# A change to a kernel

A Trainium2 kernel in raw Bass. Each change is traced through the code before it is run; then its result is given, and at the end why.

## The inputs

From the reference program:

~~~python
kernel_name = 'mk_conv_preact_d4_conv_nchw1024_r2_3c9fa2'
~~~

The reference program's inputs, by name, type and shape:

~~~text
x: float32 [8, 512, 32, 32]
L0_conv_conv_w: float32 [512, 537]
L0_conv_conv_b: float32 [512]
L1_conv_in_proj_w: float32 [1536, 512]
L1_conv_in_proj_b: float32 [1536]
L1_conv_dw_w: float32 [512, 1, 3]
L1_conv_dw_b: float32 [512]
L1_conv_dbc_w: float32 [34, 512]
L1_conv_dbc_b: float32 [34]
L1_conv_A_log: float32 [2, 8]
L1_conv_Dparam: float32 [2]
L1_conv_mobius: float32 [2, 4]
L1_conv_out_proj_w: float32 [512, 512]
L1_conv_out_proj_b: float32 [512]
L2_conv_weight: float32 [512, 512]
L2_conv_bias: float32 [512, 1]
L3_conv_weight: float32 [512, 512]
L3_conv_bias: float32 [512, 1]
~~~

## The kernel

This version passes the check below. Parts that the changes do not touch are left out, as marked.

~~~python
from contextlib import ExitStack
import numpy as np
import concourse.bass as bass
from concourse import mybir
F32, F16, I32 = mybir.dt.float32, mybir.dt.float16, mybir.dt.int32
ALU, ACT, AX = mybir.AluOpType, mybir.ActivationFunctionType, mybir.AxisListType
P = 128
B, C, H, W = 8, 512, 32, 32
N = H * W
KC = C // P
HALF = 512
NT = N // P
S, HEADS = 8, 2
DH = C // HEADS
J = 1 + 2 * S
ROW = DH + J
# ... lines 17 to 26 left out
def constants():
    v = np.arange(P)
    parts = {}
    parts["ident"] = np.eye(P)
    parts["upto"] = v[:, None] <= v[None, :]
    parts["after"] = v[:, None] > v[None, :]
    same8 = (v[:, None] // T8) == (v[None, :] // T8)
    parts["same8"] = same8
    parts["after8"] = same8 & (v[:, None] > v[None, :])
    parts["group_mean"] = ((v[:, None] // 16) == (v[None, :] // 16)) / 16.0
    parts["ones"] = np.ones((P, P))
    blocks = [(s, size) for size in (128, 64, 32, 16) for s in range(0, P, size)]
    left, right = np.zeros((P, HEADS, G)), np.zeros((P, HEADS, G))
    keep = np.ones((P, HEADS))
    for h in range(HEADS):
        groups = [g for g in range(G) if g != FAR_GROUP[h]]
        for g, (s, size) in zip(groups, blocks):
            left[s:s + size // 2, h, g] = 1
            right[s + size // 2:s + size, h, g] = 1
        left[:, h, FAR_GROUP[h]] = right[:, h, FAR_GROUP[h]] = 1
        keep[FAR_GROUP[h] * S:(FAR_GROUP[h] + 1) * S, h] = 0
    parts["left"], parts["right"] = left, right
    parts["off_left"], parts["off_right"] = BIG * (1 - left), BIG * (1 - right)
    parts["keep"] = keep
    parts["within8"] = (v[:, None] % T8) <= np.arange(T8)[None, :]
    parts["eq8"] = (v[:, None] % T8) == np.arange(T8)[None, :]
    parts["block16"] = (v[:, None] // T8) == np.arange(P // T8)[None, :]
    n = np.arange(N).reshape(NT, P).T
    y, x = n // W, n % W
    inside = np.zeros((P, NT, 5, 5))
    for r in range(5):
        for c in range(5):
            inside[:, :, r, c] = ((y + r - 2 >= 0) & (y + r - 2 < H) & (x + c - 2 >= 0) & (x + c - 2 < W))
    parts["inside"] = inside
# ... lines 61 to 66 stand in the diff
        a = np.asarray(a, np.float32).reshape(P, -1)
        at[name] = (pos, a.shape[1])
        pos += a.shape[1]
        cols.append(a)
    return at, np.concatenate(cols, axis=1)
def build(nc, d):
    at, packed = constants()
    with ExitStack() as ctx:
        def sb(name, shape, dt=F32):
            return ctx.enter_context(nc.sbuf_tensor(name, shape, dt))
        def sem(name):
            return ctx.enter_context(nc.semaphore(name))
        w_hi = {"L0": sb("w0_hi", [P, KC, C], F16), "in": sb("win_hi", [P, KC, 3 * C], F16),
                "L2": sb("w2_hi", [P, KC, C], F16), "L3": sb("w3_hi", [P, KC, C], F16)}
        w_lo = {"L0": sb("w0_lo", [P, KC, C], F16), "in": sb("win_lo", [P, KC, 3 * C], F16),
                "L2": sb("w2_lo", [P, KC, C], F16), "L3": sb("w3_lo", [P, KC, C], F16)}
        w_corr = sb("w_corr", [P, C], F16)
        w_out = sb("w_out", [P, KC, C])
        w_dbc = sb("w_dbc", [P, KC, HEADS * J])
        cst = sb("cst", [P, packed.shape[1]])
        def const(name):
            o, n = at[name]
            return cst[:, o:o + n]
        ident, upto, after, same8, after8 = map(const, ("ident", "upto", "after", "same8", "after8"))
        X = (sb("x_even", [P, KC, N]), sb("x_odd", [P, KC, N]))
        buf_a = sb("buf_a", [P, KC * N])
        buf_b = sb("buf_b", [P, KC * N + 16])
        gate = sb("gate", [P, KC, N])
        res = sb("res", [P, KC, N])
        rows = sb("rows", [P, HEADS * NT * ROW])
        work = sb("work", [P, 2 * N])
        work2 = sb("work2", [P, 7 * DH])
        scan_tmp = sb("scan_tmp", [P, 2 * NT * T8 * S])
        mv = sb("mv", [P, 2, NT, G])
        mv8 = sb("mv8", [P, NT, T8])
        md8 = sb("md8", [P, NT * T8])[:, :]
        gam = sb("gam", [S, HEADS, NT])
        a_col = sb("a_col", [S, HEADS])
        sm = sb("sm", [P, 8, 16])
        bn = [sb(f"bn{g}", [P, KC, 2, 6]) for g in range(4)]
        st = [sb(f"st{g}", [P, KC, 6]) for g in range(4)]
        shift = sb("shift", [P, 2, KC])
        minus_half = sb("minus_half", [P, 1])[:, :]
# ... lines 110 to 115 stand in the diff
        norm_row = sb("norm_row", [NT, P])[:, :]
        zero_pad = sb("zero_pad", [2, REACH])[:, :]
        def pair(t):
            v = t[:, 0:KC * N].bitcast(F16).rearrange("p (a k n) -> p a k n", a=2, k=KC)
            return v[:, 0], v[:, 1]
        a_hi, a_lo = pair(buf_a)
        b_hi, b_lo = pair(buf_b)
        gn_hi_of = (a_hi, a_hi, b_hi, b_hi)
        gn_lo_of = (a_lo, a_lo, b_lo, b_lo)
        conv_in = buf_b[:, 0:KC * (N + 2)].rearrange("p (b n) -> p b n", b=KC)
        conv_out = res[:, 2:4, :]
        yscan = buf_b[:, 0:KC * N].rearrange("p (h c d) -> p h c d", h=HEADS, c=NT)
        rows4 = rows[:, :].rearrange("p (h t r) -> p h t r", h=HEADS, t=NT)
        ytok = [rows[:, h * NT * ROW:h * NT * ROW + NT * DH].rearrange("p (t d) -> p t d", t=NT)
                for h in range(HEADS)]
        gram = rows[:, 0:NT * PITCH].rearrange("p (t w) -> p t w", t=NT)
        near = rows[:, NT * PITCH:NT * (PITCH + 2 * REACH + 1)].rearrange("p (t j) -> p t j", t=NT)
        near_shifts = bass.AP(near.tensor, near.offset, [list(near.ap[0]), [2 * REACH + 1, NT], [W, 5], [1, 5]])
        factors = rows[:, NT * (PITCH + 2 * REACH + 1):NT * (PITCH + 2 * REACH + 1) + 2 * NT * TAPS] \
            .rearrange("p (a t k) -> p a t k", a=2, t=NT)
        corr_tok = work2[:, 3 * HALF:3 * HALF + NT * TAPS].rearrange("p (t k) -> p t k", t=NT)
        arg8 = scan_tmp[:, 0:NT * T8 * S].rearrange("p (a s) -> p a s", s=S)
        mvc = scan_tmp[:, NT * T8 * S:].rearrange("p (c t s) -> p c t s", c=NT, t=T8)
        corr3 = scan_tmp[:, 0:NT * 96].rearrange("p (t a k) -> p t a k", t=NT, a=3)
        def scratch(z):
            v = X[1 - z][:, :, :].rearrange("p k n -> p (k n)")
            return [v[:, a * N:(a + 1) * N] for a in range(4)]
        mmat = work[:, 0:N]
        diag = work[:, N:2 * N]
        normed = work[:, :].rearrange("p (b n) -> p b n", b=2)
        tmp = work2[:, 0:3 * HALF].rearrange("p (b n) -> p b n", b=3)
        diag_room = scan_tmp[:, NT * 96:NT * 96 + 2 * P].rearrange("p (b n) -> p b n", b=2)
        hst = work2[:, :].rearrange("p (c d) -> p c d", c=7)
        bdbc_sb = sb("bdbc_sb", [P, HEADS * J])
        ps = [ctx.enter_context(nc.psum_tensor(f"bank{i}", [P, HALF], F32)) for i in range(8)]
        gn_ps = [ps[7][:, 2 * KC * g:2 * KC * (g + 1)].rearrange("p (k a) -> p k a", k=KC) for g in range(4)]
        norm_ps = ps[7][0:NT, P:2 * P]
        shift_ps = ps[6]
        gram_bank = (1, 2, 5, 6)
        gram_ps = lambda t: ps[gram_bank[t // 2]][:, (t % 2) * WIN:(t % 2 + 1) * WIN]
        tok_banks = ((4, 5), (6, 3))
        yt_bank = ((5, 6), (3, 4), (3, 3), (4, 4))
        dh_bank = lambda c: (5, 6, 0, 5)[c // 2]
        factor_bank = ((3, 5), (5, 3))
        in_bank = (3, 4, 6, 1, 2, 1, 2, 1, 2, 1, 4, 5, 6, 3, 2, 1, 4, 5) + (2, 1) * 3
        out_bank = (0, 1, 2, 5, 6, 0, 3, 4)
        l2_bank = (3, 4, 0, 1, 2, 5, 3, 4)
        l0_bank = (0, 1, 2, 5, 3, 4, 0, 1)
        l3_bank = (2, 5, 3, 4, 0, 1, 2, 5)
# ... lines 165 to 170 stand in the diff
        WI = {"L0": 0, "in": 1, "L2": 2, "L3": 3}
        names = """w_in_L0 w_in_in w_in_L2 w_in_L3 w_hi_L0 w_hi_in w_hi_L2 w_hi_L3 w_lo_L0 w_lo_in w_lo_rest
            w_sc_in w_max w_maxc w_maxt w_maxr w_maxb w_scl w_corrz mob_in par_in rest_in cst_in score_out score_in0 score_in1
            p_abcd p_sqrt p_count p_zero p_score p_rank a_in a_exp x_in x_out early_in
            pad_zero pad_out gram_mm gram_d norm_t norm_max norm_pow norm_row norm_out norm_in norm_m gram_ev gram_pad
            gram_out0 gram_out1 gram_out2 gram_out3 gram_in corr_msk corr_t corr_cp corr_lo
# ... lines 177 to 183 stand in the diff
                   gram_mm=NT, gram_d=NT, norm_t=1, norm_max=2, norm_pow=2, norm_row=1, norm_out=16, norm_in=16, norm_m=2, gram_ev=NT,
                   gram_pad=5, gram_out0=16, gram_out1=16, gram_out2=16, gram_out3=16, gram_in=16 * NT, corr_msk=1, corr_t=2, corr_cp=2, corr_lo=2,
                   l0_done=8, l0_evac=8, l0_add_pool=4, l0_add_dve=4, in_done=24, in_evac=24, out_done=8, out_evac=8, out_add=8,
                   l2_done=8, l2_add=8, l3_done=8, l3_add=8,
                   conv_pad=1, conv_mac=3 * KC, conv_act=KC, tok_mm=KC, tok_ev=KC, dbc_mm=1, sp_z=2,
                   sp_dve=10, sp_act=2, row_ready=1, scattered0=16 * NT, scattered1=16 * NT, scanrows0=16, scanrows1=16,
# ... lines 190 to 196 stand in the diff
                    f"gn_bias{g}": 1, f"gn_hi{g}": KC, f"gn_norm{g}": KC, f"gn_split{g}": KC}
        CMP_STEPS = 3 + 2 * NT - 1 + 1
        SCORES = 5 + 2 * 14
        def wait(eng, name, m, n):
            if n:
                eng.wait_ge(s[name], m * per[name] + n)
        def images(eng, image):
            image(0, 0)
            with eng.Fori(0, (B - 2) // 2) as j:
                image(2 * j + 1, 1)
                image(2 * j + 2, 0)
            image(B - 1, 1, True)
        def l0_added(eng, m, u):
            wait(eng, "l0_add_pool", m, (u + 2) // 2)
            wait(eng, "l0_add_dve", m, (u + 1) // 2)
        def half_of(u):
            o, half = divmod(u, 2)
            return o, slice(half * HALF, (half + 1) * HALF)
        def out_unit_of(u):
            half, o = divmod(u, KC)
            return o, slice(half * HALF, (half + 1) * HALF)
        def in_unit_at(q):
            part, u = divmod(q, 8)
            return (part,) + half_of(u)
        def is_first(m):
# ... lines 222 to 234 left out
        cmp_room = flat(gate)[:, 6 * C:6 * C + N // 2]
        score_col = md8[:, 0:HEADS * NT]
        counts = sm[:, 0:3, :]
        mob = sb("mob", [P, 40])
        rank_sum = sb("rank_sum", [P, HEADS * NT])
        wmax = sb("wmax", [P, 17])
        @block.sync
        def _(eng):
# ... lines 243 to 246 left out
            for k in range(KC):
                eng.dma_start(X[0][:, k, :], d["x"][0, k * P:(k + 1) * P, :]).then_inc(s["x_in"], 16)
# ... lines 249 to 254 left out
            eng.dma_start(bass.AP(d_norm.tensor, d_norm.offset, [[N + REACH, 2], [1, REACH]]), zero_pad).then_inc(s["pad_out"], 16)
# ... lines 256 to 258 left out
            def correlation(m):
                wait(eng, "gram_pad", m, 5)
                def band_in(pair):
                    wait(eng, f"gram_out{pair}", m, 16)
                    for t in (2 * pair, 2 * pair + 1):
                        band = bass.AP(d_gram.tensor, d_gram.offset + t * P * PITCH, [[PITCH + 1, P], [W, 5], [1, 5]])
                        eng.dma_start(corr_tok[:, t, :].rearrange("p (r c) -> p r c", r=5), band).then_inc(s["gram_in"], 16)
                def norms_around():
                    wait(eng, "norm_row", m, 1)
                    eng.dma_start(d_norm[0, REACH:REACH + N].rearrange("(t p) -> t p", t=NT), norm_row).then_inc(s["norm_out"], 16)
                    wait(eng, "norm_out", m, 16)
                    around = bass.AP(d_norm.tensor, d_norm.offset, [[1, P], [P, NT], [1, 2 * REACH + 1]])
                    eng.dma_start(near, around).then_inc(s["norm_in"], 16)
                for pair in range(NT // 2):
                    wait(eng, "gram_ev", m, 2 * pair + 2)
                    eng.dma_start(d_gram[2 * pair:2 * pair + 2].rearrange("t p w -> p t w"),
                                  gram[:, 2 * pair:2 * pair + 2, :]).then_inc(s[f"gram_out{pair}"], 16)
                    if pair:
                        band_in(pair - 1)
                if is_first(m):
                    norms_around()
                    band_in(NT // 2 - 1)
                else:
                    band_in(NT // 2 - 1)
                    norms_around()
            def image(m, z, last=False):
                first = is_first(m)
                def early(k):
                    eng.dma_start(normed[:, k % 2, :], d["x"][bass.ds(m + 1, 1), k * P:(k + 1) * P, :].rearrange("a p n -> (a p) n")).then_inc(s["early_in"], 16)
                if not (first or last):
                    wait(eng, "gn_split1", m, KC)
                    early(0)
                    early(1)
                    wait(eng, "gn_raw0", m + 1, 4)
                    early(2)
                    early(3)
# ... lines 295 to 309 stand in the diff
                    eng.dma_start(d["out"][bass.ds(m, 1), k * P:(k + 1) * P, :].rearrange("a p n -> (a p) n"), X[z][:, k, :]).then_inc(s["x_out"], 16)
            correlation(0)
            eng.wait_ge(s["p_score"], SCORES)
            for h in range(HEADS):
                eng.dma_start(d_score[h], score_col[:, NT * h:NT * h + NT]).then_inc(s["score_out"], 16)
            eng.wait_ge(s["score_out"], 16 * HEADS)
            for h in range(HEADS):
                eng.dma_start(score_rows[h], d_score[h].rearrange("p q -> (p q)").unsqueeze(0).broadcast_to([P, N])).then_inc(s[f"score_in{h}"], 16)
            eng.wait_ge(s["w_lo_L0"], KC + 1)
            weights("L2")
            weights("L3")
            images(eng, image)
            eng.wait_ge(s["x_out"], B * per["x_out"])
        @block.gpsimd
        def _(eng):
            eng.memset(corr_stage, 0.0).then_inc(s["w_corrz"], 1)
            eng.memset(zero_pad, 0.0).then_inc(s["pad_zero"], 1)
            eng.memset(minus_half, -0.5).then_inc(s["half_in"], 1)
            eng.wait_ge(s["half_in"], 1)
            def rstd(m, g):
                wait(eng, f"gn_var{g}", m, 3)
                eng.tensor_tensor(st[g][:, :, 4], st[g][:, :, 3], minus_half.broadcast_to([P, KC]), ALU.pow).then_inc(s[f"gn_rstd{g}"], 1)
            def chunk_rstd(m, g, k):
                wait(eng, f"gn_var{g}", m, 4 * k + 3)
                eng.tensor_tensor(st[g][:, k:k + 1, 4], st[g][:, k:k + 1, 3], minus_half, ALU.pow).then_inc(s[f"gn_rstd{g}"], 1)
            def pads(m):
                eng.memset(gram[:, :, 0:2], 0.0).then_inc(s["gram_pad"], 1)
                eng.memset(gram[:, :, 2 + WIN:PITCH], 0.0).then_inc(s["gram_pad"], 1)
                eng.memset(gram[:, 0, 2:2 + 64], 0.0).then_inc(s["gram_pad"], 1)
                eng.memset(gram[:, NT - 1, 2 + WIN - 64:2 + WIN], 0.0).then_inc(s["gram_pad"], 1)
                eng.memset(corr3[:, :, :, TAPS:], 0.0).then_inc(s["gram_pad"], 1)
            def norms(m):
                for half in range(2):
                    wait(eng, "norm_max", m, half + 1)
                    c = slice(half * NT // 2, (half + 1) * NT // 2)
                    eng.tensor_tensor(square[:, 1, c], square[:, 0, c], minus_half.broadcast_to([P, NT // 2]), ALU.pow).then_inc(s["norm_pow"], 1)
            def l0_add(m, z, u):
                o, c = half_of(u)
                wait(eng, "l0_evac", m, u + 1)
                eng.tensor_tensor(X[z][:, o, c], X[z][:, o, c], tmp[:, u % 3, :], ALU.add).then_inc(s["l0_add_pool"], 1)
# ... lines 350 to 355 stand in the diff
                    eng.wait_ge(s["w_lo_in"], KC)
                else:
                    wait(eng, "l3_done", m - 1, 8)
                eng.nop(nofuse=True)
                eng.memset(conv_in[:, :, 0:N + 2:N + 1], 0.0).then_inc(s["conv_pad"], 1)
                l0_added(eng, m, 7)
                eng.nop(nofuse=True)
                eng.memset(hst, 0.0).then_inc(s["h_zero"], 1)
                wait(eng, "row_ready", m, 1)
                wait(eng, "tok_ev", m, KC)
                eng.nop(nofuse=True)
                for h in range(HEADS):
                    if h and not (first or last):
                        rstd(m + 1, 0)
                    if first:
                        eng.wait_ge(s["p_rank"], h + 1)
                        eng.nop(nofuse=True)
# ... lines 373 to 378 stand in the diff
                    eng.tensor_tensor(diag.rearrange("p (c b t) -> p c b t", c=NT, t=T8),
# ... lines 380 to 396 stand in the diff
                    wait(eng, "yt_mm", m, 2 * KC)
                    eng.nop(nofuse=True)
                    pads(m + 1)
                    rstd(m, 2)
                    norms(m + 1)
                    rstd(m, 3)
                    l0_adds(m + 1, 1 - z)
                    rstd(m + 1, 1)
                else:
                    for g in (2, 3):
                        for k in range(KC):
                            chunk_rstd(m, g, k)
            rstd(0, 0)
            pads(0)
            norms(0)
            def in_low(n):
                k, v = wchunks["in"][n]
                eng.wait_ge(s["w_hi_in"], n + 1)
                eng.tensor_tensor(w_lo["in"][:, k, :], v, w_hi["in"][:, k, :], ALU.subtract).then_inc(s["w_lo_in"], 1)
            in_low(0)
            l0_add(0, 0, 0)
            in_low(1)
            l0_add(0, 0, 2)
            in_low(2)
            l0_add(0, 0, 4)
# ... lines 422 to 426 left out
        def _(eng):
# ... lines 428 to 432 left out
                eng.dma_start(par[:, col:col + n], d[name]).then_inc(s["par_in"], 16)
            eng.dma_start(par[:, TAP:TAP + 3 * KC], d["taps"]).then_inc(s["par_in"], 16)
            eng.dma_start(bdbc_sb[:, :], d["bdbc"].broadcast_to([P, HEADS * J])).then_inc(s["par_in"], 16)
            eng.dma_start(mob[:, 24:40], d["alog"].broadcast_to([P, 16])).then_inc(s["a_in"], 16)
            eng.dma_start(par[:, 56:58], d["dpar"].broadcast_to([P, 2])).then_inc(s["a_in"], 16)
            for h in range(HEADS):
                eng.dma_start(a_col[:, h:h + 1], d["alog_col"][h]).then_inc(s["a_in"], 16)
            eng.wait_ge(s["p_abcd"], 3)
            act(mob[:, 20:22], mob[:, 18:20], ACT.Sqrt).then_inc(s["p_sqrt"], 1)
            scale = lambda name: par[:, SCL + WI[name]:SCL + WI[name] + 1]
            def l0_weights():
                eng.wait_ge(s["w_scl"], 4)
                for k, v in wchunks["L0"]:
                    act(w_hi["L0"][:, k, :], v, ACT.Copy, scale=scale("L0")).then_inc(s["w_hi_L0"], 1)
                for t in range(NT):
                    a, z = (64 if t == 0 else 0), (WIN - 64 if t == NT - 1 else WIN)
                    wait(eng, "gram_mm", 0, (t | 1) + 1)
                    act(gram[:, t, 2 + a:2 + z], gram_ps(t)[:, a:z], ACT.Copy).then_inc(s["gram_ev"], 1)
                for r in range(3):
                    act(w_corr[32 * r:32 * r + 32, :], corr_stage[32 * r:32 * r + 32, :], ACT.Copy, scale=par[32 * r:32 * r + 32, SCL:SCL + 1]).then_inc(s["w_hi_L0"], 1)
            def inv(name):
                return par[:, INV + WI[name]:INV + WI[name] + 1]
            def normalize(m, g, k, x, by_chunk=False):
                if k == 0 or by_chunk:
                    wait(eng, f"gn_bias{g}", m, k + 1 if by_chunk else 1)
# ... lines 458 to 465 stand in the diff
                act(normed[:, k % 2, :], x[:, k, :], ACT.Identity, bias=st[g][:, k, 5:6], scale=st[g][:, k, 4:5]).then_inc(s[f"gn_norm{g}"], 1)
            def in_weights(n):
                eng.wait_ge(s["w_scl"], 8)
                k, v = wchunks["in"][n]
                act(v, v, ACT.Copy, scale=scale("in")).then_inc(s["w_sc_in"], 1)
                eng.wait_ge(s["w_sc_in"], n + 1)
                act(w_hi["in"][:, k, :], v, ACT.Copy).then_inc(s["w_hi_in"], 1)
            def rest_weights():
                eng.wait_ge(s["w_scl"], 12)
                for name in ("L2", "L3"):
                    for k, v in wchunks[name]:
                        act(w_hi[name][:, k, :], v, ACT.Copy, scale=scale(name)).then_inc(s["w_hi_" + name], 1)
            def shifts_copy(m, half):
                wait(eng, "corr_t", m, half + 1)
                act(corr[0:96, half * HALF:(half + 1) * HALF], shift_ps[0:96, :], ACT.Copy).then_inc(s["corr_cp"], 1)
            def l0_evac(m, u):
                o, _ = half_of(u)
                wait(eng, "l0_done", m, u + 1)
                if u >= 3:
                    l0_added(eng, m, u - 3)
                act(tmp[:, u % 3, :], ps[l0_bank[u]][:, :], ACT.Relu, bias=par[:, B0 + o:B0 + o + 1], scale=inv("L0")).then_inc(s["l0_evac"], 1)
            def out_evac(m, u):
                o, _ = out_unit_of(u)
                wait(eng, "out_done", m, u + 1)
# ... lines 490 to 492 left out
            def in_evac(m, q):
# ... lines 494 to 501 left out
                if part == 1:
                    wait(eng, "in_evac", m, q + 1)
                    act(dst, dst, ACT.Silu).then_inc(s["silu2"], 1)
# ... lines 505 to 513 left out
            def image(m, z, last=False):
                first = is_first(m)
# ... lines 516 to 521 left out
                def first_tap(k):
                    if first:
# ... lines 524 to 527 left out
                        act(conv_out[:, k % 2, :], conv_in[:, k, 1:N + 1], ACT.Identity, bias=par[:, BCONV + k:BCONV + k + 1],
# ... lines 529 to 553 left out
                if first:
# ... lines 555 to 568 left out
                def scan_factors(h):
                    for half in range(2):
                        wait(eng, "fac_tp", m, 4 * h + half + 1)
                        act(pT[:, half * HALF:(half + 1) * HALF], ps[factor_bank[h][0] + half][:, :], ACT.Copy,
                            scale=const("keep")[:, h:h + 1]).then_inc(s["fac_ptq"], 1)
# ... lines 574 to 576 left out
                def scan_y(h, j):
                    wait(eng, "y_mm", m, 4 * h + j + 1)
                    act(yscan[:, h, 2 * j:2 * j + 2, :], ps[3 + j % 2][:, :].rearrange("p (c d) -> p c d", c=2),
                        ACT.Copy).then_inc(s["y_ev"], 1)
# ... lines 581 to 598 left out
                if first:
# ... lines 600 to 605 left out
                elif not last:
# ... lines 607 to 625 left out
                if not last:
# ... lines 627 to 664 left out
        def _(eng):
# ... lines 666 to 684 left out
            xs, ys = const("grid")[:, 0:NT], const("grid")[:, NT:2 * NT]
# ... lines 686 to 725 left out
            def scales(first, n, rnd, between=None):
# ... lines 727 to 733 left out
                scl = par[:, SCL + first:SCL + first + n].bitcast(I32)
                invs = par[:, INV + first:INV + first + n].bitcast(I32)
                eng.tensor_copy(par[:, SCL + first:SCL + first + n], ps[7][:, 0:n]).then_inc(s["w_scl"], 1)
# ... lines 737 to 799 left out
            def split(m, g, k, last=False):
                wait(eng, f"gn_hi{g}", m, k + 1)
                wait(eng, f"gn_norm{g}", m, k + 1)
                hi, lo = (a_hi, a_lo) if g == 3 and last else (gn_hi_of[g], gn_lo_of[g])
                TT(lo[:, k, :], normed[:, k % 2, :], hi[:, k, :], ALU.subtract).then_inc(s[f"gn_split{g}"], 1)
            def input_stats(m, z):
                wait(eng, "x_in", m, per["x_in"])
# ... lines 807 to 831 left out
            scales(0, 1, 0, lambda: split(0, 0, 0))
            split(0, 0, 1)
            score_step(0)
            score_step(1)
            split(0, 0, 2)
            score_step(2)
            split(0, 0, 3)
# ... lines 839 to 858 left out
            def small_factors():
# ... lines 860 to 865 left out
                for h in range(HEADS):
                    TS(deq8[:, h, :], const("eq8"), par[:, 56 + h:57 + h], None, ALU.mult)
            cmp_row = cmp_room.bitcast(F16).rearrange("p (n t) -> p n t", t=NT)
            def rank_step(h, t):
# ... lines 870 to 893 left out
                if t == NT - 1:
# ... lines 895 to 899 left out
                    eng.tensor_copy(rank[:, h, :], own).then_inc(s["p_rank"], 1)
# ... lines 901 to 914 left out
            def largest(m, half):
                c = slice(half * NT // 2, (half + 1) * NT // 2)
# ... lines 917 to 921 left out
            def corr_factors(m):
                wait(eng, "norm_in", m, 16)
                TT(factors[:, 0].rearrange("p t (r c) -> p t r c", r=5),
                   near_shifts,
                   const("inside").rearrange("p (t r c) -> p t r c", t=NT, r=5), ALU.mult).then_inc(s["norm_m"], 1)
# ... lines 927 to 933 left out
            def corr_low(m, half):
                wait(eng, "corr_cp", m, half + 1)
                c = slice(half * HALF, (half + 1) * HALF)
# ... lines 937 to 965 left out
            def image(m, z, last=False):
                first = is_first(m)
                for k in range(KC):
                    if first and k == 1:
                        rest_scales()
                    if first:
# ... lines 972 to 978 left out
                    if not first:
                        TS(dst, src[:, 1:N + 1], w[1], par[:, BCONV + k:BCONV + k + 1], ALU.mult, ALU.add).then_inc(s["conv_mac"], 1)
                    wait(eng, "conv_mac", m, 3 * k + 1)
                    STT(dst, src[:, 0:N], w[0], dst, ALU.mult, ALU.add).then_inc(s["conv_mac"], 1)
                    wait(eng, "conv_mac", m, 3 * k + 2)
                    STT(dst, src[:, 2:N + 2], w[2], dst, ALU.mult, ALU.add).then_inc(s["conv_mac"], 1)
                if first:
                    ranks(1)
                if not (first or last):
# ... lines 988 to 1020 left out
                if first:
                    ranks(8)
                if not (first or last):
# ... lines 1024 to 1027 left out
                if first:
# ... lines 1029 to 1034 left out
                if not (first or last):
# ... lines 1036 to 1039 left out
                def gated(n, k, half):
                    wait(eng, "yt_mm", m, n + 1)
                    wait(eng, "silu2", m, 8)
                    wait(eng, "in_evac", m, 16 + 2 * k + 2)
                    c = slice(half * HALF, (half + 1) * HALF)
                    TT(gate[:, k, c], ps[yt_bank[k][half]][:, :], gate[:, k, c], ALU.mult).then_inc(s["y_gate"], 1)
                    wait(eng, "y_gate", m, n + 1)
                    TT(gate[:, k, c], gate[:, k, c], res[:, k, c], ALU.add).then_inc(s["y_res"], 1)
# ... lines 1048 to 1051 left out
                if first:
# ... lines 1053 to 1055 left out
                if first:
                    variance(m + 1, 0)
                elif not last:
                    split(m + 1, 0, 0)
                gated(6, 2, 1)
                gated(7, 3, 1)
                if first:
                    bias(m + 1, 0)
                elif not last:
                    split(m + 1, 0, 1)
                if last:
                    last_layers(m, z)
                    return
                for u in range(8):
                    out_unit(m, z, u)
                    if first and 2 < u < 7:
                        split(m + 1, 0, u - 3)
                    if u == 0 and not first:
                        split(m + 1, 0, 2)
                    if u == 2 and not first:
                        split(m + 1, 0, 3)
# ... lines 1077 to 1092 left out
                for k in range(KC):
                    diagonal_of(m + 1, k)
                    gram_evac(m + 1, 4 + k)
                    split(m, 2, k)
# ... lines 1097 to 1117 left out
                split(m, 3, 0)
                split(m, 3, 1)
                l0_unit(m + 1, 1 - z, 0)
                l0_unit(m + 1, 1 - z, 1)
                split(m, 3, 2)
                l0_unit(m + 1, 1 - z, 2)
                split(m, 3, 3)
# ... lines 1125 to 1133 left out
                for u in range(1, 4):
                    add_unit(m, z, u, 3)
                    split(m + 1, 1, u - 1)
                split(m + 1, 1, 3)
                for u in range(4, 8):
                    add_unit(m, z, u, 3)
            def last_layers(m, z):
                for u in range(8):
                    if u == 7:
                        split(m, 2, 0)
# ... lines 1144 to 1149 left out
                split(m, 2, 1)
                chunk_bias(m, 2, 3)
                split(m, 2, 2)
                split(m, 2, 3)
                for u in range(8):
# ... lines 1155 to 1160 left out
                    if 5 <= u < 7:
                        split(m, 3, u - 5, True)
                chunk_bias(m, 3, 3)
                split(m, 3, 2, True)
                split(m, 3, 3, True)
# ... lines 1166 to 1170 left out
            def scan_masks(m, h):
# ... lines 1172 to 1175 left out
                left = const("left").rearrange("p (h g) -> p h g", h=HEADS)[:, h]
                right = const("right").rearrange("p (h g) -> p h g", h=HEADS)[:, h]
                TT(mv[:, 0], dtg, left.unsqueeze(1).broadcast_to([P, NT, G]), ALU.mult).then_inc(s["fac_mv"], 1)
                TT(mv[:, 1], dtg, right.unsqueeze(1).broadcast_to([P, NT, G]), ALU.mult).then_inc(s["fac_mv"], 1)
                TT(mv8[:, :, :], dt.unsqueeze(2).broadcast_to([P, NT, T8]),
                   const("within8").unsqueeze(1).broadcast_to([P, NT, T8]), ALU.mult).then_inc(s["fac_mv"], 1)
                TT(mvc[:, :, :, :], cst_c.unsqueeze(2).broadcast_to([P, NT, T8, S]),
                   const("eq8").unsqueeze(1).unsqueeze(3).broadcast_to([P, NT, T8, S]), ALU.mult).then_inc(s["fac_mv"], 1)
            def scan_factors(m, h, z):
# ... lines 1185 to 1188 left out
                wait(eng, "dh_mm", m, 4 * h)
# ... lines 1190 to 1202 left out
                for half in range(2):
                    c = slice(4 * half, 4 * half + 4)
# ... lines 1205 to 1215 left out
                TT(m8, m8, const("within8").unsqueeze(1).broadcast_to([P, NT, T8]), ALU.mult).then_inc(s["fac_8"], 1)
                wait(eng, "fac_8", m, 5 * h + 4)
                TT(m8, m8, deq8[:, h, :].unsqueeze(1).broadcast_to([P, NT, T8]), ALU.add).then_inc(s["fac_8"], 1)
            def scan_states(m, h):
                far = FAR_GROUP[h] * S
                hp = slice(far, far + S)
                if h == 0:
                    wait(eng, "h_zero", m, 1)
                else:
                    wait(eng, "y_mm", m, 4 * h)
                for c in range(NT - 1):
                    wait(eng, "dh_mm", m, 4 * h + c // 2 + 1)
# ... lines 1228 to 1236 left out
                for half in range(2):
                    wait(eng, "mm_m", m, 2 * h + half + 1)
                    c = slice(half * HALF, (half + 1) * HALF)
# ... lines 1240 to 1269 left out
            split(0, 1, 0)
            maxima("L3", [v for _, v in wchunks["L3"]][0:2], 13)
            split(0, 1, 1)
            maxima("L3", [v for _, v in wchunks["L3"]][2:4], 15)
            split(0, 1, 2)
            split(0, 1, 3)
            images(eng, image)
        @block.tensor
        def _(eng):
# ... lines 1279 to 1281 left out
            def exchange(rnd, n):
# ... lines 1283 to 1285 left out
                mm(ps[7][:, 0:n], const("ones")[0:n, :], par[0:n, WMAX:WMAX + n], True, True).then_inc(s["w_maxb"], 1)
            def gn_sum(m, g):
                wait(eng, f"gn_stat{g}", m, per[f"gn_stat{g}"])
                mm(gn_ps[g], const("group_mean"), st[g][:, :, 0:2], True, True).then_inc(s[f"gn_sum{g}"], 1)
            def chunk_sum(m, g, k):
# ... lines 1291 to 1293 left out
                mm(gn_ps[g][:, k, :], const("group_mean"), st[g][:, k, 0:2], True, True).then_inc(s[f"gn_sum{g}"], 1)
            def passes(wname, col, g, k, c, bank, start, stop, last=False):
                oc = slice(col * P, (col + 1) * P)
                his, los = (a_hi, a_lo) if g == 3 and last else (gn_hi_of[g], gn_lo_of[g])
# ... lines 1298 to 1301 left out
            def gram_of(m, between=None):
                if is_first(m):
                    for k in range(KC):
                        wait(eng, "gn_split0", m, k + 1)
                        for t in range(NT):
                            a, z = (64 if t == 0 else 0), (WIN - 64 if t == NT - 1 else WIN)
                            tok, win = slice(t * P, (t + 1) * P), slice(t * P - 64 + a, t * P - 64 + z)
# ... lines 1309 to 1314 left out
                for t in range(NT):
                    a, z = (64 if t == 0 else 0), (WIN - 64 if t == NT - 1 else WIN)
                    tok, win = slice(t * P, (t + 1) * P), slice(t * P - 64 + a, t * P - 64 + z)
# ... lines 1318 to 1345 left out
            def layer(m, stage, bank_ready, after_second=None, after_fifth=None, last=False):
                banks = (l2_bank, l3_bank)[stage - 2]
                for k in range(KC):
                    wait(eng, f"gn_split{stage}", m, k + 1)
                    for u in range(4):
# ... lines 1351 to 1353 left out
                        ins = passes(f"L{stage}", o, stage, k, c, banks[u], k == 0, k == KC - 1, last)
                        if k == KC - 1:
                            ins.then_inc(s[f"l{stage}_done"], 1)
                    if last and k == 0:
# ... lines 1358 to 1360 left out
                for u in range(4, 8):
                    o, c = half_of(u)
                    bank_ready(u)
                    for k in range(KC):
                        ins = passes(f"L{stage}", o, stage, k, c, banks[u], k == 0, k == KC - 1, last)
# ... lines 1366 to 1368 left out
                    if last and stage == 2:
                        if 4 <= u < 7:
                            chunk_sum(m, 3, u - 4)
            def image(m, z, last=False):
                first = is_first(m)
                pfac, qfac, pT, qT = scratch(z)
                def in_step(q, k):
                    part, o, c = in_unit_at(q)
                    if k == 0:
                        if q < 5 and q != 2 and not first:
# ... lines 1379 to 1383 left out
                    if q == 0:
                        wait(eng, "gn_split1", m, k + 1)
                        if first:
# ... lines 1387 to 1397 left out
                def tokens(k):
                    wait(eng, "conv_act", m, k + 1)
                    if first and k == 0:
                        eng.wait_ge(s["rest_in"], 32)
                    if k == 0:
                        wait(eng, "in_evac", m, 2)
                        if not first:
# ... lines 1405 to 1420 left out
                if first:
# ... lines 1422 to 1430 left out
                if not (first or last):
                    gn_sum(m + 1, 0)
                filler(4)
                def scan_sums(h):
# ... lines 1435 to 1438 left out
                    offl = const("off_left").rearrange("p (h g) -> p h g", h=HEADS)[:, h].unsqueeze(1).broadcast_to([P, NT, G])
                    offr = const("off_right").rearrange("p (h g) -> p h g", h=HEADS)[:, h].unsqueeze(1).broadcast_to([P, NT, G])
# ... lines 1441 to 1447 left out
                    mm(b7[0:S, 320:328], const("ones")[:, 0:S], r[:, :, DH], True, True).then_inc(s["fac_mm"], 1)
# ... lines 1449 to 1455 left out
                def factor_rows(h, a):
# ... lines 1457 to 1461 left out
                    if h and a == 1:
                        wait(eng, "y_ev", m, 4)
# ... lines 1464 to 1469 left out
                def scan_inner(h):
# ... lines 1471 to 1478 left out
                    for c in range(NT - 1):
# ... lines 1480 to 1485 left out
                        if c % 2 == 1 or c == NT - 2:
                            ins.then_inc(s["dh_mm"], 1)
                def scan_y(h):
                    r = rows4[:, h]
                    for c in range(NT):
                        j = c // 2
                        wait(eng, "m_ev", m, 2 * h + 2)
                        if j >= 2:
                            wait(eng, "y_ev", m, 4 * h + j - 1)
                        out = ps[3 + j % 2][:, (c % 2) * DH:(c % 2 + 1) * DH]
                        ins = mm(out, mmat[:, c * P:(c + 1) * P], r[:, c, 0:DH], True, c == 0)
                        if c > 0:
                            wait(eng, "h_st", m, 7 * h + c)
                            ins = mm(out, qT[:, c * P:(c + 1) * P], hst[:, c - 1, :], False, True)
                        if c % 2 == 1:
                            ins.then_inc(s["y_mm"], 1)
                scan_sums(0)
                piece(6)
                factor_rows(0, 0)
                piece(2)
                factor_rows(0, 1)
                scan_inner(0)
                scan_sums(1)
                filler(1)
                scan_y(0)
                factor_rows(1, 0)
                piece(2)
                factor_rows(1, 1)
                scan_inner(1)
                piece(6)
                scan_y(1)
                def y_chunk(k, half):
                    if k == 0 and half == 0:
# ... lines 1519 to 1525 stand in the diff
                        ins = eng.transpose(ps[yt_bank[k][half]][:, (t % 4) * P:(t % 4 + 1) * P],
                                            ytok[k // 2][:, t, (k % 2) * P:(k % 2 + 1) * P], ident)
                    ins.then_inc(s["yt_mm"], 1)
                def out_part(u, k):
                    o, c = out_unit_of(u)
                    return mm(ps[out_bank[u]][:, :], w_out[:, k, o * P:(o + 1) * P], gate[:, k, c], k == 0, k == KC - 1)
                for k in (0, 1):
                    y_chunk(k, 0)
                    y_chunk(k, 1)
                piece(1)
                wait(eng, "in_evac", m, 23)
                for k in (0, 1):
                    wait(eng, "y_res", m, 2 * k + 1)
                    out_part(0, k)
                    out_part(2, k)
                piece(3)
                out_part(3, 0)
                out_part(3, 1)
                wait(eng, "in_evac", m, 24)
                out_part(1, 0)
                out_part(1, 1)
                y_chunk(2, 0)
                y_chunk(3, 0)
                wait(eng, "y_res", m, 4)
                out_part(4, 0)
                out_part(4, 1)
                if first:
                    gn_sum(m + 1, 0)
                wait(eng, "y_res", m, 5)
                out_part(0, 2)
                out_part(1, 2)
                wait(eng, "y_res", m, 6)
# ... lines 1558 to 1563 left out
                wait(eng, "y_res", m, 7)
                out_part(4, 2)
                wait(eng, "y_res", m, 8)
                out_part(4, 3).then_inc(s["out_done"], 1)
                for u in range(5, 8):
                    if u == 5:
                        wait(eng, "out_evac", m, 1)
                    else:
                        wait(eng, "y_gate", m, u + 1)
# ... lines 1573 to 1575 left out
                    if last:
                        chunk_sum(m, 2, u - 5)
                if not last:
                    wait(eng, "out_evac", m, 5)
                    gram_of(m + 1, lambda: gn_sum(m, 2))
                def l2_bank_ready(u):
                    if u < 3:
                        wait(eng, "out_evac", m, (7, 8, 6)[u])
                    elif u < 6:
                        if not last:
# ... lines 1586 to 1588 left out
                if first:
                    eng.wait_ge(s["w_lo_rest"], 2 * KC)
                layer(m, 2, l2_bank_ready, after_fifth=None if last else lambda: norm_rows(m + 1), last=last)
                if not last:
# ... lines 1593 to 1611 left out
                def l3_bank_ready(u):
                    if last:
# ... lines 1614 to 1618 left out
                layer(m, 3, l3_bank_ready, after_second=None if last else lambda: gn_sum(m + 1, 1), last=last)
# ... lines 1620 to 1650 left out
def kernel(**inputs):
    import concourse.bacc as bacc
    from concourse.bass_utils import run_bass_kernel_spmd as run
    g = {k: np.asarray(v) for k, v in inputs.items()}
# ... lines 1655 to 1658 left out
    arrays = {
        "x": g["x"].reshape(B, C, N),
# ... lines 1661 to 1677 left out
    for name, a in arrays.items():
        feed["in_" + name] = a = np.ascontiguousarray(a)
        d[name] = nc.dram_tensor("in_" + name, a.shape, mybir.dt.from_np(a.dtype), kind="ExternalInput").ap()
    d["out"] = nc.dram_tensor("out_x", (B, C, N), F32, kind="ExternalOutput").ap()
# ... lines 1682 to 1684 left out
~~~

## The check

Each version is built for the chip and then run in the instruction-level simulator with its race detector on. The run must end, and the outputs must be finite and agree with the reference within bounds. A version can fail by a data race, a semaphore race, a deadlock, NaN or inf, wrong values, a read of memory that it has not written, or a refusal by the build. The simulator fills memory that was never written with NaN and refuses most reads of bytes that still belong to an earlier tile.

## Change 1, to the kernel above

~~~diff
--- before.py
+++ after.py
@@ -61,6 +61,7 @@
     step = np.arange(W - 1, dtype=np.float32) / np.float32(W - 1)
     line = np.concatenate([np.float32(-1) * (np.float32(1) - step) + step, [np.float32(1)]]).astype(np.float32)
     parts["grid"] = np.concatenate([line[x], line[y]], axis=1)
+    parts["token"] = np.repeat(n[:, :, None], 2, axis=2).astype(np.int32).view(np.float32)
     at, cols = {}, []
     pos = 0
     for name, a in parts.items():
@@ -110,6 +111,7 @@
         par = sb("par", [P, 64])
         corr = sb("corr", [P, 2 * HALF], F16)
         rank = sb("rank", [P, HEADS, NT], I32)
+        order = sb("order", [P, HEADS, NT, 2], I32)
         deq8 = sb("deq8", [P, HEADS, T8])
         amat = sb("amat", [P, HEADS, S])
         square = sb("square", [P, 2, NT])
@@ -165,6 +167,7 @@
         d_gram = nc.dram_tensor("d_gram", (NT, P, PITCH), F32, kind="Internal").ap()
         d_norm = nc.dram_tensor("d_norm", (1, N + 2 * REACH), F32, kind="Internal").ap()
         d_scan = [nc.dram_tensor(f"d_scan{h}", (N, ROW), F32, kind="Internal").ap() for h in range(HEADS)]
+        d_order = [nc.dram_tensor(f"d_order{h}", (N, 2), I32, kind="Internal").ap() for h in range(HEADS)]
         d_score = [nc.dram_tensor(f"d_score{h}", (P, NT), F32, kind="Internal").ap() for h in range(HEADS)]
         d_y = [nc.dram_tensor(f"d_y{h}", (N, DH), F32, kind="Internal").ap() for h in range(HEADS)]
         B0, BIN, BCONV, BOUT, BL2, BL3, TAP, WMAX, SCL, INV = 0, 4, 16, 20, 24, 28, 32, 44, 48, 52
@@ -177,7 +180,7 @@
             l0_done l0_evac l0_add_pool l0_add_dve in_done in_evac out_done out_evac out_add l2_done l2_add l3_done l3_add
             conv_pad conv_mac conv_act tok_mm tok_ev dbc_mm sp_z sp_dve sp_act row_ready scattered0 scattered1 scanrows0 scanrows1
             fac_mv fac_mm fac_arg fac_exp fac_gam fac_pq fac_8 fac_diag fac_tp fac_ptq mm_m m_ev dh_mm h_zero h_st y_mm y_ev y_out0 y_out1 y_in00 y_in01 y_in10 y_in11
-            yt_mm y_gate y_res silu2 half_in""".split()
+            yt_mm y_gate y_res silu2 half_in order_out order_in""".split()
         gn_names = [f"gn_{what}{g}" for g in range(4) for what in ("raw", "stat", "sum", "var", "rstd", "bias", "hi", "norm", "split")]
         s = {n: sem(n) for n in names + gn_names}
         per = dict(x_in=16 * KC, early_in=16 * KC, x_out=16 * KC,
@@ -190,7 +193,7 @@
                    fac_mv=8, fac_mm=2 * HEADS, fac_arg=3 * HEADS, fac_exp=3 * HEADS, fac_gam=HEADS, fac_pq=3 * HEADS,
                    fac_8=5 * HEADS, fac_diag=HEADS, fac_tp=4 * HEADS, fac_ptq=4 * HEADS, mm_m=2 * HEADS,
                    m_ev=2 * HEADS, dh_mm=4 * HEADS, h_zero=1, h_st=7 * HEADS, y_mm=4 * HEADS, y_ev=4 * HEADS,
-                   y_out0=64, y_out1=64, y_in00=8 * NT, y_in01=8 * NT, y_in10=8 * NT, y_in11=8 * NT, yt_mm=2 * KC, y_gate=2 * KC, y_res=2 * KC, silu2=8)
+                   y_out0=16 * NT, y_out1=16 * NT, y_in00=16, y_in01=16, y_in10=16, y_in11=16, yt_mm=2 * KC, y_gate=2 * KC, y_res=2 * KC, silu2=8)
         for g in range(4):
             offset = 1 if g >= 2 else 0
             per |= {f"gn_raw{g}": 3 * KC, f"gn_stat{g}": 2 + offset, f"gn_sum{g}": 1, f"gn_var{g}": 3 + offset, f"gn_rstd{g}": 1,
@@ -295,15 +298,26 @@
                 for h in range(HEADS):
                     wait(eng, f"scattered{h}", m, 16 * NT)
                     eng.dma_start(rows4[:, h], d_scan[h].rearrange("(c p) r -> p c r", p=P)).then_inc(s[f"scanrows{h}"], 16)
-                for h in range(HEADS):
-                    for j in range(4):
-                        wait(eng, "y_ev", m, 4 * h + j + 1)
-                        eng.dma_start(d_y[h].rearrange("(c p) r -> p c r", p=P)[:, 2 * j:2 * j + 2, :],
-                                      yscan[:, h, 2 * j:2 * j + 2, :]).then_inc(s[f"y_out{h}"], 16)
+                if first:
+                    eng.wait_ge(s["order_out"], 16 * NT * HEADS)
+                    for h in range(HEADS):
+                        eng.dma_start(order[:, h], d_order[h].rearrange("(c p) r -> p c r", p=P)).then_inc(s["order_in"], 16)
+                def y_load(h):
+                    wait(eng, f"y_out{h}", m, 16 * NT)
+                    for half in range(2):
+                        t = slice(half * NT // 2, (half + 1) * NT // 2)
+                        eng.dma_start(ytok[h][:, t, :], d_y[h].rearrange("(t p) r -> p t r", p=P)[:, t, :]).then_inc(s[f"y_in{h}{half}"], 16)
+                def x_load(k):
+                    eng.dma_start(X[1 - z][:, k, :], d["x"][bass.ds(m + 1, 1), k * P:(k + 1) * P, :].rearrange("a p n -> (a p) n")).then_inc(s["x_in"], 16)
+                y_load(0)
                 if not last:
+                    wait(eng, "dh_mm", m, 4 * HEADS)
+                    for k in range(KC - 1):
+                        x_load(k)
                     wait(eng, "y_mm", m, 4 * HEADS)
-                    for k in range(KC):
-                        eng.dma_start(X[1 - z][:, k, :], d["x"][bass.ds(m + 1, 1), k * P:(k + 1) * P, :].rearrange("a p n -> (a p) n")).then_inc(s["x_in"], 16)
+                    x_load(KC - 1)
+                y_load(1)
+                if not last:
                     correlation(m + 1)
                 for k in range(KC):
                     wait(eng, "l3_add", m, 2 * k + 2)
@@ -350,6 +364,10 @@
             def l0_adds(m, z):
                 for u in range(0, 8, 2):
                     l0_add(m, z, u)
+            def order_out(h, tiles):
+                for t in tiles:
+                    eng.indirect_dma_start(d_order[h], bass.IndirectOffsetOnAxis(ap=rank[:, h, t:t + 1], axis=0),
+                                           const("token")[:, 2 * t:2 * t + 2].bitcast(I32), None).then_inc(s["order_out"], 16)
             def image(m, z, last=False):
                 first = is_first(m)
                 if first:
@@ -373,6 +391,8 @@
                     for t in range(NT):
                         eng.indirect_dma_start(d_scan[h], bass.IndirectOffsetOnAxis(ap=rank[:, h, t:t + 1], axis=0),
                                                rows4[:, h, t, :], None).then_inc(s[f"scattered{h}"], 16)
+                    if first:
+                        order_out(0, range(5 * h, 5 + 3 * h))
                 def diagonal(h):
                     wait(eng, "fac_8", m, 5 * h + 5)
                     wait(eng, "m_ev", m, 2 * h)
@@ -380,17 +400,23 @@
                                       md8[:, :].rearrange("p (c t) -> p c t", c=NT).unsqueeze(2).broadcast_to([P, NT, 16, T8]),
                                       const("block16").unsqueeze(1).unsqueeze(3).broadcast_to([P, NT, 16, T8]),
                                       ALU.mult).then_inc(s["fac_diag"], 1)
-                def gather(h):
-                    wait(eng, f"y_out{h}", m, 64)
-                    wait(eng, "y_mm", m, 4 * (h + 1))
+                def y_scatter(h, j):
+                    wait(eng, "y_ev", m, 4 * h + j + 1)
                     eng.nop(nofuse=True)
-                    for t in range(NT):
-                        eng.indirect_dma_start(ytok[h][:, t, :], None, d_y[h],
-                                               bass.IndirectOffsetOnAxis(ap=rank[:, h, t:t + 1], axis=0)).then_inc(s[f"y_in{h}{2 * t // NT}"], 16)
+                    for c in (2 * j, 2 * j + 1):
+                        eng.indirect_dma_start(d_y[h], bass.IndirectOffsetOnAxis(ap=order[:, h, c, 0:1], axis=0),
+                                               yscan[:, h, c, :], None).then_inc(s[f"y_out{h}"], 16)
                 diagonal(0)
+                if first:
+                    order_out(1, range(NT))
+                    eng.wait_ge(s["order_in"], 16 * HEADS)
+                y_scatter(0, 0)
+                y_scatter(0, 1)
                 diagonal(1)
-                gather(0)
-                gather(1)
+                y_scatter(0, 2)
+                y_scatter(0, 3)
+                for j in range(4):
+                    y_scatter(1, j)
                 if first:
                     rstd(m + 1, 0)
                 if not last:
@@ -458,8 +484,8 @@
                 if k == 0 and g == 0:
                     wait(eng, "x_in", m, per["x_in"])
                 if k == 0 and g == 2:
-                    wait(eng, "y_out0", m, 64)
-                    wait(eng, "y_out1", m, 64)
+                    wait(eng, "y_out0", m, 16 * NT)
+                    wait(eng, "y_out1", m, 16 * NT)
                 act((a_hi if g == 3 and by_chunk else gn_hi_of[g])[:, k, :], x[:, k, :], ACT.Identity, bias=st[g][:, k, 5:6], scale=st[g][:, k, 4:5]).then_inc(s[f"gn_hi{g}"], 1)
                 if k >= 2:
                     wait(eng, f"gn_split{g}", m, k - 1)
@@ -1519,7 +1545,7 @@
                         wait(eng, "h_st", m, 7 * HEADS)
                     if k == 1 and half == 0:
                         wait(eng, "y_ev", m, 4 * HEADS)
-                    wait(eng, f"y_in{k // 2}{half}", m, 8 * NT)
+                    wait(eng, f"y_in{k // 2}{half}", m, 16)
                     if k >= 2:
                         wait(eng, "y_gate", m, (3, 4, 5, 6)[2 * half + k - 2])
                     for t in range(4 * half, 4 * half + 4):
~~~

### Trace

1. Hunks in order.
 - Constants: a 16-column `token`, int32 bits viewed as float32.
 - SBUF: `order` [128,2,8,2] I32.
 - DRAM: `d_order[h]` (1024,2) I32.
 - Semaphores: `order_out` and `order_in` are new. `per` has y_out0/1 at 128 instead of 64, and the four y_in at 16 instead of 64.
 - Sync: the stores of yscan go. An order load, `y_load` and `x_load` come in, and three X chunks now wait on `dh_mm`.
 - Pool: `order_out` is added, and the gathers are replaced by `y_scatter` interleaved with the diagonals.
 - ACT: waits on y_out0/1 become 16*NT. PE: waits on y_in become 16.

2. Token constant. `np.repeat(n[:, :, None], 2, axis=2)` gives [128,8,2] with n = t*128+p. After astype(int32) and a same-size view, `np.asarray(a, np.float32)` converts nothing, so the bits survive as small subnormals. Columns 2t and 2t+1 both hold token n, and `.bitcast(I32)` makes source and `d_order` one dtype, so the DMA does no cast. No arithmetic engine touches these columns. The `cst_in` lines are left out; the read follows `p_rank`, which DVE raises after work on the packed constants.

3. Space. Main terms in bytes: fp16 weights 49152 and w_corr 1024; w_out 8192; w_dbc 544; cst about 5096; X 32768; buf_a 16384; buf_b 16448; gate and res 32768; rows 17472; work 8192; work2 7168; scan_tmp 4096; the small ones about 7000. That is near 206400. The growth is 128 + 64 = 192. Against about 208 KiB about 6 KiB remains, subject to left-out lines. No refusal is shown.

4. Order table counts. In the `for h` loop `order_out(0, range(5 * h, 5 + 3 * h))` gives tiles 0..4 for h=0 and 5..7 for h=1. After `diagonal(0)`, `order_out(1, range(NT))` gives eight more. That is 16 DMAs of 16 = 256, which equals `16 * NT * HEADS`. Each reads `rank` after the `p_rank` waits of h+1. Rank being a permutation, which the scan rows already need, every row of `d_order` is written once. Sync then loads both heads, +32, and Pool waits `16 * HEADS` = 32. Both waits are for full counts; the Trainium skill's DMA page says that an intermediate value does not tell which bytes have landed, and that DMAs in flight that share a semaphore can fill each other's count.

5. Meaning. d_order[rank[n]] = n, so order[p,h,c,0] is the token at scan row c*128+p. `y_scatter` writes yscan[p,h,c,:] to d_y[token]. `y_load` reads "(t p) r -> p t r", so ytok[p,t] is token t*128+p, as the gather by rank gave. Halves are t 0..3 and 4..7, matching `y_in{k // 2}{half}` for t in 4*half..4*half+3. The index operand is a [128,1] int32 column like rank's; the out-offset form is the one `d_scan` uses.

6. Semaphore counts. y_out{h}: j=0..3, two tiles each, eight DMAs, 128 per image. At m=0 the wait is 128, at m=3 it is 512, at m=7 it is 1024, all full totals. y_in: one DMA per head and half, 16 per image. Can the next image's increments meet this image's wait? Scatters of m+1 follow Pool's `wait(eng, "yt_mm", m, 2 * KC)`, which follows the y_in waits, which follow sync's y_out waits. ACT waits y_out before group 2 of image m, so before its `y_ev` of m+1. That question closes.

7. Deadlock over the interleaving: Pool now waits y_ev 1 and 2 before `diagonal(1)`. Does head 0 need `diagonal(1)`? That diagonal itself waits `m_ev` 2, and `scan_y(0)` on PE needs m_ev 2 and h_st 1..7 of head 0, while `scan_states` runs its c loop before the half loop. PE issues `scan_y(0)` before `factor_rows(1, 0)` and `factor_rows(1, 1)`, the second of which waits y_ev 4, so ACT must evacuate head 0 first anyway. No printed line links y_ev 1..4 to fac_diag 2. `order_in` needs sync to pass `scattered0/1` and 256 of order_out; every one of those DMAs is issued before Pool's wait.

8. Sync order: y_load(0), three x loads, x load 3, y_load(1). `y_load(0)` needs y_out0 128, so y_ev 4 and `diagonal(1)`, neither of which needs sync again. dh_mm 8 and y_mm 8 come from PE before `y_chunk(0, 0)`, which is PE's first y_in wait. PE reaches y_chunk(2,0) later; y_load(1) needs only y_ev 8. No cycle appears. The last image skips the x loads and keeps both y loads.

9. Early x loads over scratch. `scratch(z)` makes X[1-z] chunks 0..3 pfac, qfac, pT, qT. Could chunks 0..2 still be read? The wait is dh_mm 4*2 = 8. Increments come at c=1,3,5,6 per head, so 8 is the end of `scan_inner(1)`. After it, `scan_y(1)` reads mmat, rows4, `qT` and hst. Only chunk 3 is live, and its load waits y_mm 8. MATMULs complete in program order by the skill's TensorE page, so earlier transposes and mm_m reads are finished too. Writers of pfac, qfac and pT precede PE's reads. The inner lines of scan_inner are left out, but they lie before the last `dh_mm` increment.

10. ytok over rows. Removed: `wait(eng, "y_mm", m, 4 * (h + 1))` in the gather. ytok[h] overlays rows4[:, h], read by `r[:, c, 0:DH]`. The path now runs y_mm 4h+4, ACT's wait in `scan_y`, y_ev 4h+4, Pool's wait before y_scatter(h,3), DMA, y_out{h}, sync. The order holds. Head 0's region ends at 2048 of 2184 words, so head 1's rows are untouched. Scan-row loads and scatters end before that chain.

11. yscan and d_y. The scatter reads buf_b asynchronously; ACT's group-2 write waits y_out0 and y_out1 at 128 each, and DVE's lo follows gn_hi. Next image's conv writes come later still. d_y of image m is read by y_load; m+1 scatters follow yt_mm of m, hence the y_in completions. Scatters within an image write distinct tokens, the same shape of access as the d_scan scatters.

12. Neighbours on Pool: each scatter has its wait and a nop before it. `pads(m + 1)` over rows still follows yt_mm 2*KC. `order` is written once and only read afterwards.

13. Weighing: no fault stands on the printed lines. The riskiest access is the load into X[1-z] chunks 0..2 while scan_y(1) still runs, closed by `wait(eng, "dh_mm", m, 4 * HEADS)` together with chunk 3 being kept behind y_mm. Residual doubt lies in the left-out scan lines. The forecast is a pass.

Verdict before the run: it passes the check (chance of passing: 86 in 100).

### Result

The version passed the check. It also gave the right result on a Trainium2 chip.

## Why change 1 passed

A near version failed with a semaphore race:

~~~text
SemaphoreRace: SP (I-118) waits for semaphore $214 order_out >= 128, which can be met by Pool (I-544) (incremented it to 96), Pool (I-547) (incremented it to 112), Pool (I-550) (incremented it to 128) and also by Pool (I-550) (incremented it to 128), Pool (I-555) (incremented it to 144), Pool (I-558) (incremented it to 160): on hardware the wait may pass after either.
~~~

From that version to this one:

~~~diff
--- before.py
+++ after.py
@@ -300,6 +300,6 @@
                     eng.dma_start(rows4[:, h], d_scan[h].rearrange("(c p) r -> p c r", p=P)).then_inc(s[f"scanrows{h}"], 16)
                 if first:
+                    eng.wait_ge(s["order_out"], 16 * NT * HEADS)
                     for h in range(HEADS):
-                        eng.wait_ge(s["order_out"], 16 * NT * (h + 1))
                         eng.dma_start(order[:, h], d_order[h].rearrange("(c p) r -> p c r", p=P)).then_inc(s["order_in"], 16)
                 def y_load(h):
~~~

The near version broke at the single semaphore `order_out`, which counts sixteen indirect DMAs that can be in flight together. In the first image Pool issues `order_out(0, range(5 * h, 5 + 3 * h))`, five tiles and then three, so 128 counts belong to `d_order[0]`. Then `order_out(1, range(NT))` adds 128 more for `d_order[1]`.

The near version waited per head, `16 * NT * (h + 1)`, so first for 128. The message names that wait, `order_out >= 128`, and lists increments reaching 144 and 160 among those that could meet it. Increments from head 1's DMAs can fill the count while part of a head 0 DMA has not landed, so the load of `order[:, 0]` could read unfinished rows of `d_order[0]`.

The Trainium skill's DMA page gives the rule: with DMAs in flight on one semaphore, an intermediate value does not say which bytes have landed. `eng.wait_ge(s["order_out"], 16 * NT * HEADS)` asks for 256, which is every increment there is, so only completion of all sixteen meets it.

`order_in` is likewise awaited at its full 32. Each image's `y_out` wait is for a full 128 more, and the next image's scatters follow Pool's `yt_mm` wait, which depends on loads behind those `y_out` waits.

The trace in hindsight. The forecast was right. Step 4 decided it: five, three and eight DMAs make 256, equal to `16 * NT * HEADS`, and both new waits take full counts. It invoked the shared-semaphore rule that the near version breaks. Step 6 did the same for `y_out` and `y_in` across images. Steps 3, 7 and 9 leaned on left-out lines: constants behind some sizes, the middle of the scan code, and the body of `scan_inner`. The pass settles the check's side of those doubts, for space, deadlock and the early X loads; the separate chip run gave the right result.

To carry over. When several indirect DMAs that may be in flight together share one semaphore, check that each wait on it asks for the total of all increments issued up to a point that later ones cannot pass, and not for a subtotal that can also be filled by increments ordered neither after the wait nor after the increments it counts.
